# A change to a kernel

A Trainium2 kernel in raw Bass. Each change is traced through the code before it is run; then its result is given, and at the end why.

## The inputs

The reference program's inputs, by name, type and shape:

~~~text
L0_attn_x: float32 [2, 1024, 128]
L0_attn_Wq: float32 [128, 128]
L0_attn_bq: float32 [128]
L0_attn_Wk: float32 [128, 128]
L0_attn_bk: float32 [128]
L0_attn_Wv: float32 [128, 128]
L0_attn_bv: float32 [128]
L0_attn_Wa: float32 [16, 128]
L0_attn_ba: float32 [16]
L0_attn_Wb: float32 [16, 128]
L0_attn_bb: float32 [16]
L0_attn_conv_q: float32 [128, 1, 4]
L0_attn_conv_k: float32 [128, 1, 4]
L0_attn_conv_v: float32 [128, 1, 4]
L0_attn_Wo: float32 [128, 128]
L0_attn_bo: float32 [128]
L0_ffn_w_gate: float32 [352, 128]
L0_ffn_w_up: float32 [352, 128]
L0_ffn_w_down: float32 [128, 352]
L1_attn_Wqkv: float32 [128, 384]
L1_attn_bqkv: float32 [384]
L1_attn_Wproj: float32 [128, 128]
L1_attn_bproj: float32 [128]
L1_ffn_gate_w: float32 [128, 8]
L1_ffn_sh_gate: float32 [128, 256]
L1_ffn_sh_up: float32 [128, 256]
L1_ffn_sh_down: float32 [256, 128]
L1_ffn_rt_gate: float32 [8, 128, 256]
L1_ffn_rt_up: float32 [8, 128, 256]
L1_ffn_rt_down: float32 [8, 256, 128]
~~~

## The kernel

This version passes the check below. Parts that the changes do not touch are left out, as marked.

~~~python
import concourse.bass as bass
from concourse import mybir
from contextlib import ExitStack
F32 = mybir.dt.float32
BF16 = mybir.dt.bfloat16
I32 = mybir.dt.int32
ALU = mybir.AluOpType
ACT = mybir.ActivationFunctionType
AX = mybir.AxisListType
BATCH, SEQ, D = 2, 1024, 128
TOKENS = BATCH * SEQ
P = 128
TILES = TOKENS // P
# ... lines 14 to 21 left out
EXPERTS = 8
SLOTS = TILES + EXPERTS - 1
# ... lines 24 to 26 left out
class Chain:
    def __init__(self, eng, sem):
        self.eng, self.sem, self.n = eng, sem, 0
    def mark(self, instruction):
        instruction.then_inc(self.sem, 1)
        self.n += 1
        return self.n
    def link(self, instruction):
        self.mark(instruction)
        self.eng.wait_ge(self.sem, self.n)
class Kernel:
    def __init__(self, nc, ctx):
        self.nc, self.ctx, self.stage = nc, ctx, 0
        self.x = self.sb("residual", [P, TILES, D])
        self.stats = self.sb("ln_stats", [P, TILES, 6])
        self.eps = self.sb("ln_eps", [P, 1])
        self.ident = self.sb("ident", [P, P])
# ... lines 44 to 48 left out
    def tile_stats(self, first, count):
        for t in range(first, first + count):
            ins = self.nc.vector.bn_stats(self.stats[:, t, :], self.x[:, t, :])
        return ins
    def sb(self, name, shape, dt=F32, ctx=None):
        return (ctx or self.ctx).enter_context(self.nc.sbuf_tensor(name, shape, dt))
    def ps(self, name, shape, dt=F32, ctx=None):
        return (ctx or self.ctx).enter_context(self.nc.psum_tensor(name, shape, dt))
    def sem(self, name):
        if self.stage_sems is None:
            return self.ctx.enter_context(self.nc.semaphore(name))
        self.stage_sems.append(self.nc.alloc_semaphore(name=name))
        return self.stage_sems[-1]
# ... lines 62 to 68 left out
def keep_busy(k, bank, count):
    for _ in range(count):
        k.nc.tensor.matmul(bank, k.ident[:, :], k.ident[:, :].unsqueeze(1).to_broadcast([P, BANK // P, P]), start=True, stop=True)
class Norm:
    def __init__(self, k, tag, ctx, xn=None):
        self.k, self.nc = k, k.nc
        self.stats = k.stats
# ... lines 76 to 99 left out
    def on_vector_apply(self, dve, at=0, count=TILES):
# ... lines 101 to 107 left out
    def __init__(self, k, tag, width, ctx, spare=None):
# ... lines 109 to 111 left out
        self.scale = k.sb(f"q_scale{tag}", [P, 2, self.nb], ctx=ctx)
# ... lines 113 to 121 left out
    def on_vector(self, ch, src, slot, s_y, halves=False):
        nc, xs, magic = self.nc, self.xs[:, :], self.magic[:, slot, :]
        ch.link(nc.vector.tensor_reduce(self.amax, self.blocks(src), AX.X, ALU.max, apply_absolute_value=True))
# ... lines 125 to 132 left out
        at = [self.half(s) for s in range(2)]
# ... lines 134 to 136 left out
    def on_gpsimd_round(self, slot, at=slice(None)):
# ... lines 138 to 144 left out
class Prepare:
# ... lines 146 to 164 left out
    def on_gpsimd(self, pool):
# ... lines 166 to 168 left out
        nc.gpsimd.affine_select(out=k.ident[:, :], in_=k.ident[:, :], compare_op=ALU.not_equal, fill=1.0,
                                base=0, pattern=[[-1, P]], channel_multiplier=1).then_inc(k.s_ident, 1)
# ... lines 171 to 176 left out
        nc, ch = self.nc, Chain(dve, self.s_dve)
# ... lines 178 to 202 left out
def fp4_ffn(k, tag, a, moe=None, delta=None, causal=None):
# ... lines 204 to 209 left out
    with ExitStack() as ctx:
# ... lines 211 to 218 left out
        gu = k.ps(f"gu{tag}", [P, 2, 2, BANK], ctx=ctx)
# ... lines 220 to 228 left out
        with nc.Block() as block:
# ... lines 230 to 305 left out
            def _(pe):
# ... lines 307 to 353 left out
                def project_last(s):
# ... lines 355 to 357 left out
                    for t, (o, n) in enumerate(KT):
                        ins = nc.tensor.matmul(y[:, s, 0:D], hqT[0:n, s, t, :], k.down_wT[0:n, t, :], start=False, stop=(t == len(KT) - 1),
                                               skip_group_check=True)
# ... lines 361 to 435 left out
HEADS = 16
DH = D // HEADS
TAPS = 4
CHUNK = 32
CHUNKS = SEQ // CHUNK
NC = BATCH * CHUNKS
PAIRS = CHUNK // 2
NORM_EPS = 1e-6
class Delta:
# ... lines 445 to 448 left out
        self.ones = k.sb("ones", [P, 1], ctx=ctx)
        self.pick = k.sb("pick", [P, DH, P], ctx=ctx)
        self.place = k.sb("place", [P, DH, P], ctx=ctx)
# ... lines 452 to 471 left out
    def on_gpsimd(self, pool):
# ... lines 473 to 478 left out
        nc.gpsimd.affine_select(out=heads(self.same_head), in_=heads(self.same_head), compare_op=ALU.is_ge, fill=0.0, base=0,
                                pattern=[[-DH, HEADS], [0, DH]], channel_multiplier=1).then_inc(self.s_mask, 1)
        pool.wait_ge(self.s_mask, 3)
        nc.gpsimd.affine_select(out=heads(self.same_head), in_=heads(self.same_head), compare_op=ALU.is_ge, fill=0.0,
                                base=DH - 1, pattern=[[DH, HEADS], [0, DH]], channel_multiplier=-1).then_inc(self.s_mask, 1)
# ... lines 484 to 524 left out
def delta_front(k, delta, kT, decay, nab, bv, qpad, qdiag, xnT):
# ... lines 526 to 528 left out
    GROUP = BANK // P
# ... lines 530 to 741 left out
def delta_scan(k, delta, hist, qT, kT, decay, nab, bv, s1, qpad, qdiag, xnT):
# ... lines 743 to 748 left out
    UNIT = BANK // 2
    with ExitStack() as ctx:
# ... lines 751 to 768 left out
        s_prod, s_sum, s_u, s_y, s_w, s_o1, s_o2, s_dec, s_added, s_state, s_kept = (
# ... lines 770 to 781 left out
        with nc.Block() as block:
# ... lines 783 to 912 left out
            def _(dve):
# ... lines 914 to 919 left out
                def weights(kind, p):
# ... lines 921 to 925 left out
                    if kind == OWN:
                        u = sums[:, kind, 2]
                        nc.vector.tensor_tensor(u, sums[:, kind, 1], bv[:, two, :], ALU.add).then_inc(s_ub, 1)
# ... lines 929 to 932 left out
                    nc.vector.tensor_tensor(wt[:, kind, 2, :], u[:, 1, :], wt[:, kind, 0, :], ALU.add).then_inc(s_w[kind], 1)
# ... lines 934 to 941 left out
                def join_through(p):
                    dve.wait_ge(s_o2[THROUGH], p + 1)
                    dve.wait_ge(s_added[THROUGH], p + 1)
                    nc.vector.tensor_tensor(hist[:, THROUGH, p], decayed[:, THROUGH], outer2[:, THROUGH], ALU.add).then_inc(s_state[THROUGH], 1)
# ... lines 946 to 967 left out
                nc.vector.tensor_scalar(delta.q_norm[:, 1, :], delta.q_norm[:, 0, :], NORM_EPS, None, ALU.add).then_inc(s_qn, 1)
                dve.wait_ge(s_qn, 1)
                nc.vector.reciprocal(delta.q_scale[:, :], delta.q_norm[:, 1, :])
def delta_starts(k, delta, hist, first, qT, qa, decay, s1, qw, z, zT, za, zw, spare):
# ... lines 972 to 977 left out
    with ExitStack() as ctx:
        ends = spare[:, 0:2 * BATCH * CHUNKS * DH // NC, :].rearrange("p t n -> p (t n)").rearrange(
# ... lines 980 to 982 left out
        S = k.sb("S", [P, 2, BATCH, P], ctx=ctx)
        psR = k.ps("psR", [P, 2, BANK // P, P], ctx=ctx)
        psS = k.ps("psS", [P, 2, BANK // P, P], ctx=ctx)
        s_qa = k.sem("s_qa")
        s_ends, s_fin, s_chain, s_R, s_T, s_S, s_z, s_cleared, s_early = (
            k.sem(n) for n in ("s_ends", "s_fin2", "s_chain", "s_R", "s_T", "s_S", "s_z", "s_first_cleared", "s_early"))
        by_chunk = hist[:, :, LAST].rearrange("p k e (b n) -> p k b n e", b=BATCH)
        with nc.Block() as block:
            @block.gpsimd
            def _(pool):
# ... lines 993 to 997 left out
                for kind in range(2):
                    nc.gpsimd.tensor_copy(ends[:, :, kind].rearrange("p n b e -> p b n e"), by_chunk[:, kind]).then_inc(s_ends, 1)
# ... lines 1000 to 1039 left out
            def _(dve):
# ... lines 1041 to 1047 left out
                for c in range(CHUNKS - 1):
# ... lines 1049 to 1053 left out
                    nc.vector.tensor_tensor(R[:, (c + 1) % 2], psR[:, c % 2, 0:BATCH],
                                            delta.same_head[:, :].unsqueeze(1).to_broadcast([P, BATCH, P]), ALU.mult).then_inc(s_R, 1)
# ... lines 1056 to 1059 left out
            def _(act):
                def spread(c):
# ... lines 1062 to 1068 left out
                    else:
                        for kind in range(2):
                            nc.scalar.copy(fin[:, c % RING, kind].rearrange("p b (h e) -> p b h e", e=DH),
                                           by_chunk[:, kind, :, c, :].unsqueeze(2).to_broadcast([P, BATCH, HEADS, DH])).then_inc(s_fin, 1)
                spread(0)
                spread(1)
                for c in range(CHUNKS):
# ... lines 1076 to 1080 left out
                    nc.scalar.copy(S[:, c % 2], psS[:, c % 2, 0:BATCH]).then_inc(s_S, 1)
                    if c - CHUNKS // 2 - 3 in EARLY_Z:
                        act.wait_ge(s_z, CHUNKS // 2)
                        nc.scalar.copy(*z_group(z, zT, c - CHUNKS // 2 - 3)).then_inc(s_early, 1)
def z_group(z, zT, c):
    at = slice(c * BANK // CHUNK, (c + 1) * BANK // CHUNK)
    return (zT[:, :, at].rearrange("p t n -> p n t"), z[:, c * BANK:(c + 1) * BANK].rearrange("p (n t) -> p n t", t=CHUNK))
def z_scaled(pool, k, zT, za, zw, decay, w1, c):
    at = slice(c * BANK // CHUNK, (c + 1) * BANK // CHUNK)
# ... lines 1090 to 1094 left out
def delta_out(k, delta, hist, first, z, kT, decay, w1, qw, zT, za, zw, oT, spare):
# ... lines 1096 to 1103 left out
    with ExitStack() as ctx:
        ps = k.ps("out_ps", [P, NB, 2, PAIRS, PERB], ctx=ctx)
        through = k.sb("through", [P, 2, LAST, DH, PERB], ctx=ctx)
        extra = spare[:, 0:8, :].rearrange("p t n -> p (t n)").rearrange("p (a q n) -> p a q n", a=2, q=PAIRS)
        s_joined = k.sem("s_joined")
        s_res, s_z, s_za, s_first, s_weighed, s_ready, s_dots, s_extra, s_o, s_copied, s_y = (
            k.sem(n) for n in ("s_dres", "s_zcopied", "s_za", "s_first", "s_weighed", "s_ready", "s_dots", "s_extra", "s_o", "s_ocopied", "s_y"))
# ... lines 1111 to 1115 left out
        with nc.Block() as block:
# ... lines 1117 to 1123 left out
            def _(pe):
# ... lines 1125 to 1134 left out
                def add_extra(n):
                    c = ORDER[n]
                    pe.wait_ge(s_extra, n + 1)
                    nc.tensor.matmul(ps[:, c, 0], k.ident[:, :], extra[:, n % 2], start=False, stop=True).then_inc(s_o, 1)
# ... lines 1139 to 1167 left out
            def _(dve):
                for n, c in enumerate(ORDER):
# ... lines 1170 to 1177 left out
                    nc.vector.tensor_tensor(first[:, 1:, :, at], first[:, 1:, :, at], through[:, n % 2], ALU.add).then_inc(s_joined, 1)
                    nc.vector.tensor_tensor(late, late, spread(by_pair(zT[:, :, :])[:, :, 1, at], PAIRS), ALU.mult).then_inc(s_weighed, 1)
                    if n >= 1:
                        dve.wait_ge(s_weighed, n + 1)
                        nc.vector.tensor_tensor(hist[:, 0, :, :, at], hist[:, 0, :, :, at], late, ALU.add).then_inc(s_ready, 1)
# ... lines 1183 to 1186 left out
                    nc.vector.tensor_tensor(extra[:, n % 2, 0], extra[:, n % 2, 0], za[:, 0, at], ALU.add).then_inc(s_extra, 1)
                for n, c in enumerate(ORDER):
                    dve.wait_ge(s_y, n + 1)
                    for t in range(PER_TILE * c, PER_TILE * (c + 1)):
                        ins = nc.vector.scalar_tensor_tensor(k.x[:, t, :], z[:, t * P:(t + 1) * P], delta.q_scale[:, t:t + 1], k.x[:, t, :],
                                                             ALU.mult, ALU.add)
                    ins.then_inc(s_res, 1)
                    dve.wait_ge(s_res, n + 1)
                    k.tile_stats(PER_TILE * c, PER_TILE)
            @block.scalar
            def _(act):
                for c in LATE_Z:
                    nc.scalar.copy(*z_group(z, zT, c)).then_inc(s_z, 1)
                for n, c in enumerate(ORDER):
                    act.wait_ge(s_o, n + 1)
                    to = oT[:, c * BANK:(c + 1) * BANK].rearrange("p (n q t) -> p t q n", t=2, q=PAIRS)
                    for t in range(2):
                        ins = nc.scalar.copy(to[:, t], ps[:, c, t])
# ... lines 1205 to 1210 stand in the diff
        self.shared_gu = k.sb("m_shared_gu", [P, 2, INNER], ctx=ctx)
        self.shared_down = k.sb("m_shared_down", [P, HALVES, D], ctx=ctx)
        self.gu = k.sb("m_gu", [P, EXPERTS, 2 * INNER], ctx=ctx)
        self.down = k.sb("m_down", [P, EXPERTS, HALVES * D], ctx=ctx)
        self.not_yet = k.sb("m_not_yet", [P, P], ctx=ctx)
# ... lines 1216 to 1225 stand in the diff
        self.s_w, self.s_c = k.sem("s_mw"), k.sem("s_mc")
        self.LOADS = 7
    def on_sync(self, k, sp, w):
# ... lines 1229 to 1232 left out
        for m, name in enumerate(("rt_gate", "rt_up")):
            sp.dma_start(self.gu[:, :, m * INNER:(m + 1) * INNER], w[name].rearrange("e p i -> p e i")).then_inc(self.s_w, 16)
        sp.dma_start(self.down[:, :, :].rearrange("p e (t c) -> p e t c", c=D),
# ... lines 1236 to 1250 stand in the diff
    return dram.rearrange("(p t) c -> p t c", t=TILES)
def moe_ffn(k, moe, rows_dram, result_dram, tag, out=None):
    nc = k.nc
    NB = TOKENS // BANK
    GROUP = BANK // P
    ET = [P, EXPERTS, TILES]
    with ExitStack() as ctx:
        f = lambda name, shape, dt=F32: k.sb(f"{name}{tag}", shape, dt, ctx=ctx)
        ln = Norm(k, tag, ctx)
        xnT = f("xnT", [P, TOKENS])
        xs = f("xs", [P, TILES, D])
# ... lines 1262 to 1276 stand in the diff
        rowsT, silu, h, hT = f("rowsT", [P, 2, P]), f("r_silu", [P, 2, INNER]), f("r_h", [P, 2, INNER]), f("r_hT", [P, 2, INNER])
        back = f("back", [P, TILES, D])
        bank = k.ps(f"m_bank{tag}", [P, 8, BANK], ctx=ctx)
        shared_gu = bank[:, 0:4, :].rearrange("p (h m) c -> p h m c", m=2)
        shared_y = bank[:, 4:6, :]
        logits, counts, numbers = bank[:, 6, :], bank[:, 7, :], bank[:, 6, 0:2 * SLOTS]
        gu, tph, y, tpx = bank[:, 0:2, :], bank[:, 2:4, :], bank[:, 4:6, :], bank[:, 6:8, :]
        names = ("s_ndve", "s_ntp", "s_xnT", "s_lg", "s_top", "s_score", "s_hot", "s_cnt", "s_rdve", "s_xs", "s_kept", "s_slot", "s_number", "s_lane",
                 "s_found", "s_filled", "s_source", "s_target", "s_which", "s_sgu", "s_ssilu", "s_sh", "s_sy", "s_sres")
        (s_ndve, s_tp, s_xnT, s_lg, s_top, s_score, s_hot, s_cnt, s_dve, s_xs, s_kept, s_slot, s_number, s_lane, s_found, s_filled, s_source,
# ... lines 1287 to 1292 stand in the diff
        within, totals = (counts[:, n * BANK // 2:n * BANK // 2 + TILES * EXPERTS].rearrange("p (e t) -> p e t", t=TILES) for n in range(2))
# ... lines 1294 to 1299 stand in the diff
                for g in range(NB):
                    sp.wait_ge(s_xs, GROUP * (g + 1))
                    sp.dma_start(by_partition(rows_dram)[:, GROUP * g:GROUP * (g + 1), :], xs[:, GROUP * g:GROUP * (g + 1), :]).then_inc(s_kept, 16)
                sp.wait_ge(s_stored, 16 * SLOTS)
                for g in range(4):
                    sp.dma_start(back[:, 4 * g:4 * g + 4, :], by_partition(result_dram[0:TOKENS, :])[:, 4 * g:4 * g + 4, :]).then_inc(s_back[g], 16)
                if out is not None:
                    for g in range(4):
                        sp.wait_ge(s_added, g + 1)
                        sp.dma_start(out.rearrange("b (t p) c -> p (b t) c", p=P)[:, 4 * g:4 * g + 4, :], k.x[:, 4 * g:4 * g + 4, :]
                                     ).then_inc(s_out, 16)
# ... lines 1311 to 1319 stand in the diff
                    nc.gpsimd.indirect_dma_start(out=rows[:, j, :], out_offset=None, in_=rows_dram[:, :],
                                                 in_offset=bass.IndirectOffsetOnAxis(ap=source[:, j:j + 1], axis=0)).then_inc(s_rows[j], 16)
                pool.wait_ge(s_target, 1)
                for j in range(SLOTS):
                    pool.wait_ge(s_res, j + 1)
                    nc.gpsimd.indirect_dma_start(out=result_dram[:, :],
                                                 out_offset=bass.IndirectOffsetOnAxis(ap=target[:, j:j + 1], axis=0),
                                                 in_=results[:, j, :], in_offset=None).then_inc(s_stored, 16)
            @block.tensor
            def _(pe):
                def turn(g):
                    for t in range(GROUP * g, GROUP * (g + 1)):
                        pe.wait_ge(ln.s_xn, t + 1)
                        ins = nc.tensor.transpose(shared_gu[:, g // 2, g % 2, (t % GROUP) * P:(t % GROUP + 1) * P], ln.xn[:, t, :], k.ident[:, :])
                    ins.then_inc(s_tp, 1)
                def route(g):
                    pe.wait_ge(s_xnT, g + 1)
                    for t in range(GROUP * g, GROUP * (g + 1)):
                        ins = nc.tensor.matmul(logits[:, t * EXPERTS:(t + 1) * EXPERTS], xnT[:, t * P:(t + 1) * P],
                                               moe.router[:, :], start=True, stop=True)
                    ins.then_inc(s_lg, 1)
                def count():
                    pe.wait_ge(s_hot, 1)
                    hot = flat(onehot[:, :, :])
                    for n, to in enumerate((moe.not_yet, moe.ones)):
                        ins = nc.tensor.matmul(counts[:, n * BANK // 2:n * BANK // 2 + TILES * EXPERTS], to[:, :], hot, start=True, stop=True)
                    ins.then_inc(s_cnt, 1)
# ... lines 1347 to 1354 stand in the diff
                    return nc.tensor.matmul(shared_gu[:, half, m, :], moe.shared_gu[:, m, half * P:(half + 1) * P],
                                            xnT[:, c * BANK:(c + 1) * BANK], start=True, stop=True)
                def shared_gate_up(c, half):
# ... lines 1358 to 1362 left out
                def shared_project(c):
# ... lines 1364 to 1366 left out
                    for t in range(GROUP):
                        for half in range(HALVES):
                            ins = nc.tensor.matmul(shared_y[:, c % 2, t * D:(t + 1) * D], shared_hT[:, half, t * P:(t + 1) * P],
                                                   moe.shared_down[:, half, :], start=(half == 0), stop=(half == HALVES - 1))
                    ins.then_inc(s_sy, 1)
                def to_columns(j):
# ... lines 1373 to 1377 left out
                    nc.tensor.transpose(tpx[:, j % 2, 0:P], rows[:, j, :], k.ident[:, :]).then_inc(s_tx, 1)
                def gate_up(j):
                    pe.wait_ge(s_xT, j + 1)
                    if j >= 2:
                        pe.wait_ge(s_h, j - 1)
                    else:
                        pe.wait_ge(s_sh, HALVES * NB)
                    nc.tensor.matmul(gu[:, j % 2, :], rowsT[:, j % 2, :], moe.gu[:, bass.ds(owner[j], 1), :],
                                     start=True, stop=True).then_inc(s_gu, 1)
                def turn_h(j):
                    pe.wait_ge(s_h, j + 1)
                    if j >= 2:
                        pe.wait_ge(s_hT, j - 1)
                    for t in range(HALVES):
                        ins = nc.tensor.transpose(tph[:, j % 2, t * P:(t + 1) * P], h[:, j % 2, t * P:(t + 1) * P], k.ident[:, :])
                    ins.then_inc(s_th, 1)
                def down(j, e):
                    pe.wait_ge(s_hT, j + 1)
                    if j >= 2:
                        pe.wait_ge(s_res, j - 1)
                    else:
                        pe.wait_ge(s_sres, NB - 1 + j)
                    for t in range(HALVES):
                        ins = nc.tensor.matmul(y[:, j % 2, 0:D], hT[:, j % 2, t * P:(t + 1) * P],
                                               moe.down[:, bass.ds(e, 1), t * D:(t + 1) * D], start=(t == 0), stop=(t == HALVES - 1))
                    ins.then_inc(s_y, 1)
                def expert_of(j):
                    return pe.value_load(which[0:1, j:j + 1], min_val=0, max_val=EXPERTS - 1)
                keep_busy(k, shared_y[:, 0, :], 2)
                turn(0)
                turn(1)
                pe.wait_ge(moe.s_w, moe.LOADS * 16)
# ... lines 1410 to 1433 left out
                for j in range(SLOTS):
                    if j + 1 < SLOTS:
                        gate_up(j + 1)
                    if j + 2 < SLOTS:
                        to_columns(j + 2)
                        owner[j + 2] = expert_of(j + 2)
                    if j >= 1:
                        down(j - 1, owner.pop(j - 1))
# ... lines 1442 to 1449 stand in the diff
                    act.wait_ge(s_tx, j + 1)
                    if j >= 2:
                        act.wait_ge(s_gu, j - 1)
                    nc.scalar.copy(rowsT[:, j % 2, :], tpx[:, j % 2, 0:P]).then_inc(s_xT, 1)
                def hidden_columns(j):
# ... lines 1455 to 1457 left out
                    nc.scalar.copy(hT[:, j % 2, :], tph[:, j % 2, 0:INNER]).then_inc(s_hT, 1)
# ... lines 1459 to 1465 left out
                for g in range(NB):
                    act.wait_ge(s_tp, g + 1)
                    nc.scalar.copy(xnT[:, g * BANK:(g + 1) * BANK], shared_gu[:, g // 2, g % 2, :]).then_inc(s_xnT, 1)
# ... lines 1469 to 1473 left out
                shared_act(1)
                act.wait_ge(s_score, 1)
                for t in range(TILES):
# ... lines 1477 to 1483 stand in the diff
                columns(1)
                for j in range(SLOTS):
                    act.wait_ge(s_gu, j + 1)
                    if j >= 2:
                        act.wait_ge(s_h, j - 1)
                    nc.scalar.activation(silu[:, j % 2, :], gu[:, j % 2, 0:INNER], ACT.Silu).then_inc(s_silu, 1)
# ... lines 1490 to 1495 stand in the diff
                def shared_hidden(n):
                    dve.wait_ge(s_ssilu, n + 1)
                    if n >= 2:
# ... lines 1499 to 1501 left out
                def shared_residual(c):
                    dve.wait_ge(s_sy, c + 1)
                    xr = k.x[:, GROUP * c:GROUP * (c + 1), :].rearrange("p t c -> p (t c)")
                    nc.vector.scalar_tensor_tensor(xr, shared_y[:, c % 2, :], 0.5, xr, ALU.mult, ALU.add).then_inc(s_sres, 1)
                def chosen_expert():
                    dve.wait_ge(s_lg, NB)
                    nc.vector.tensor_reduce(top[:, :], te, AX.X, ALU.max).then_inc(s_top, 1)
                    dve.wait_ge(s_top, 1)
                    ch.link(nc.vector.tensor_tensor(eq[:, :, :], te, wide(top[:, :], [P, TILES, EXPERTS]), ALU.is_equal))
                    ch.link(nc.vector.tensor_tensor(ordered[:, :, :], eq[:, :, :],
                                                    moe.falling[:, :].unsqueeze(1).to_broadcast([P, TILES, EXPERTS]), ALU.mult))
                    ch.link(nc.vector.tensor_reduce(first[:, :], ordered[:, :, :], AX.X, ALU.max))
                    nc.vector.tensor_tensor(by_tile(onehot), ordered[:, :, :], wide(first[:, :], [P, TILES, EXPERTS]),
                                            ALU.is_equal).then_inc(s_hot, 1)
                def sorted_place():
# ... lines 1517 to 1542 stand in the diff
                    dve.wait_ge(s_filled, 1)
                    nc.vector.tensor_scalar(source[:, :], filled[:, :], -1.0, 0.0, ALU.add, ALU.max).then_inc(s_source, 1)
                def targets():
# ... lines 1546 to 1559 stand in the diff
                chosen_expert()
                for n in range(HALVES):
                    shared_hidden(n)
                sorted_place()
# ... lines 1564 to 1573 left out
                for j in range(SLOTS):
                    dve.wait_ge(s_silu, j + 1)
                    if j >= 2:
                        dve.wait_ge(s_th, j - 1)
                    nc.vector.tensor_tensor(h[:, j % 2, :], silu[:, j % 2, :], gu[:, j % 2, INNER:2 * INNER], ALU.mult).then_inc(s_h, 1)
                    if j >= 2:
                        result(j - 2)
# ... lines 1581 to 1593 stand in the diff
STORED = (((0, 2), (1, 3)), ((0, 3), (0, 1)))
GATHERED = (((0, 2), (0, 4)), ((2, 4), (0, 4)))
ROWS = [[slot for first, end in ranges for slot in range(first, end)] for ranges in STORED]
ORDER = [[rows[n] for first, end in ranges for n in range(first, end)] for rows, ranges in zip(ROWS, GATHERED)]
# ... lines 1598 to 1600 left out
SCALE = float(DH) ** -0.5
# ... lines 1602 to 1625 left out
    at, out = 0, []
# ... lines 1627 to 1631 left out
def half_of(u, half):
    out = []
    for j, par, f, o, n in pieces_of(u)[1]:
        low, high = (0, BANK) if half is None else (half * BANK // 2, (half + 1) * BANK // 2)
        low, high = max(o, low), min(o + n, high)
# ... lines 1637 to 1655 left out
def ring_table():
# ... lines 1657 to 1663 left out
    place = {x: n for n, x in enumerate(order)}
    return {x: (n % SLOTS_ST, order[n - SLOTS_ST] if n >= SLOTS_ST else None) for x, n in place.items()}
class CausalWeights:
    LOADS = 6
    def __init__(self, k, ctx):
# ... lines 1669 to 1671 left out
        self.wide = k.sb("c_wide", [P, 2, D], ctx=ctx)
        self.s_w = k.sem("s_cw")
    def on_sync(self, sp, w):
# ... lines 1675 to 1677 left out
        sp.dma_start(self.wide[:, 0, :], w["bqkv"][2 * D:].rearrange("(a n) -> a n", a=1).to_broadcast([P, D])).then_inc(self.s_w, 16)
        sp.dma_start(self.wide[:, 1, :], w["bproj"].rearrange("(a n) -> a n", a=1).to_broadcast([P, D])).then_inc(self.s_w, 16)
        sp.dma_start(self.proj[:, :], w["wproj"]).then_inc(self.s_w, 16)
def causal_attention(k, weights, parts_dram, tag="_c"):
# ... lines 1682 to 1686 left out
    with ExitStack() as ctx:
# ... lines 1688 to 1690 left out
        wqkv, wp, bias, wide = weights.qkv, weights.proj, weights.bias, weights.wide
# ... lines 1692 to 1704 left out
        ones = k.sb("c_ones", [PARTS, SEQ], BF16, ctx=ctx)
# ... lines 1706 to 1714 left out
        bank = k.ps("c_bank", [P, 8, BANK], ctx=ctx)
# ... lines 1716 to 1718 left out
        (s_ldve, s_t, s_xT, s_qk, s_hi, s_rest, s_mid, s_lo, s_v, s_vcopy, s_set, s_fill, s_bias, s_ones, s_fresh) = (
            k.sem(n) for n in ("s_cldve", "s_ct", "s_cxT", "s_qk", "s_hi", "s_rest", "s_mid", "s_lo", "s_v",
                               "s_vcopy", "s_cset", "s_cfill", "s_cbias", "s_cones", "s_cfresh"))
        s_out = k.sem("s_parts")
        s_gat = [k.sem(f"s_gather{g}") for g in range(len(GROUPS))]
        (s_mx, s_nm, s_neg, s_split, s_ms, s_tm, s_tme, s_row, s_st, s_pt, s_mk, s_av, s_ot, s_den, s_rec, s_bc, s_yn,
         s_y) = (
            k.sem(n) for n in ("s_mx", "s_nm", "s_neg", "s_split", "s_ms", "s_tm", "s_tme", "s_row", "s_st", "s_pt",
                               "s_mk", "s_av", "s_ot", "s_den", "s_crec", "s_bc", "s_yn", "s_cy"))
        s_yt = [k.sem("s_yt0"), k.sem("s_yt1")]
        s_sum = k.sem("s_csum")
# ... lines 1730 to 1738 left out
        def first_head(eng, m, b):
            eng.wait_ge(s_lo, 4 * b + m + 3)
            o = HALFP * b
            for slot in ORDER[m]:
                eng.dma_start((QA, KA)[m][o:o + DH, 0, :], parts[0:P:HEADS, m, slot, b * SEQ:(b + 1) * SEQ]).then_inc(s_gat[0], 16)
# ... lines 1744 to 1757 left out
        with nc.Block() as block:
            @block.sync
            def _(sp):
                sp.wait_ge(s_ones, 1)
                for b in range(BATCH):
                    o = HALFP * b + MAXROW
                    sp.dma_start(KA[o:o + PARTS, :, :], ones[:, :].unsqueeze(1).to_broadcast([PARTS, HEADS, SEQ])).then_inc(s_fill, 16)
# ... lines 1765 to 1806 left out
            def _(pool):
                nc.gpsimd.memset(ones[:, :], 1.0).then_inc(s_ones, 1)
# ... lines 1809 to 1820 left out
                for n, base in enumerate((0, HALFP, -HALFP)):
                    nc.gpsimd.affine_select(out=shifted[:, n, :], in_=zb[:, :], compare_op=ALU.not_equal, fill=1.0, base=base,
                                            pattern=[[-1, P]], channel_multiplier=1).then_inc(s_set, 1)
                    nc.gpsimd.affine_select(out=shifted[:, 3 + n, :], in_=zb[:, :], compare_op=ALU.is_ge, fill=MASKED, base=base,
                                            pattern=[[-1, P]], channel_multiplier=1).then_inc(s_set, 1)
# ... lines 1826 to 1834 left out
                def add_bias():
                    pool.wait_ge(s_w, 6 * 16)
                    pool.wait_ge(ln.s_xn, TILES)
                    nc.gpsimd.tensor_tensor(k.x[:, :, :], k.x[:, :, :], wide[:, 1, :].unsqueeze(1).to_broadcast([P, TILES, D]),
                                            ALU.add).then_inc(s_bias, 1)
                def split(h):
# ... lines 1841 to 1848 left out
                    nc.gpsimd.tensor_tensor(q[:, :, 0, :], nm, z, ALU.add).then_inc(s_split, 1)
                    pool.wait_ge(s_split, 4 * h + 2)
                    nc.gpsimd.tensor_tensor(lf, nm, q[:, :, 0, :], ALU.subtract).then_inc(s_split, 1)
                    pool.wait_ge(s_split, 4 * h + 3)
                    nc.gpsimd.tensor_tensor(q[:, :, 1, :], lf, z, ALU.add).then_inc(s_split, 1)
                    pool.wait_ge(s_split, 4 * h + 4)
                    nc.gpsimd.tensor_tensor(q[:, :, 2, :], lf, q[:, :, 1, :], ALU.subtract).then_inc(s_ms, 1)
                def causal(u):
                    _, pieces = pieces_of(u)
                    starts = [pieces[m][3] + P * (PLACE[pieces[m][0]] // 2 - pieces[m][2]) for m in MASKS[u % NST]]
                    if starts:
                        pool.wait_ge(s_pt, u + 1)
                        for n, at in enumerate(starts):
                            diag = PT[:, u % PRING, :, at:at + P]
                            ins = nc.gpsimd.affine_select(out=diag, in_=diag, compare_op=ALU.is_ge, fill=0.0, base=0,
                                                          pattern=[[0, BATCH], [1, P]], channel_multiplier=-1)
# ... lines 1865 to 1875 left out
            def _(dve):
# ... lines 1877 to 1879 left out
                def low(n):
                    dve.wait_ge(s_mid, n + 1)
                    hi, mid, lo = SLOT[n % 2]
                    nc.vector.tensor_tensor(part(n, lo), rest[:, n % RING, :], part(n, mid),
                                            ALU.subtract).then_inc(s_lo, 1)
                for n in range(NQK):
# ... lines 1886 to 1889 left out
                    nc.vector.scalar_tensor_tensor(rest[:, n % RING, :], bank[:, 4 + n % RING, :], bias[:, m:m + 1],
                                                   part(n, SLOT[m][0]), ALU.add, ALU.subtract).then_inc(s_rest, 1)
# ... lines 1892 to 1895 left out
                for g in range(4):
                    dve.wait_ge(s_v, g + 1)
                    b, j0 = g * 4 // QT, g * 4 % QT
                    nc.vector.tensor_tensor(V[:, b, j0:j0 + 4, :, 0:DH], bank[:, g, :].rearrange("p (j h d) -> p j h d", j=4, d=DH),
                                            wide[:, 0, :].rearrange("p (h d) -> p h d", d=DH).unsqueeze(1).to_broadcast([P, 4, HEADS, DH]),
                                            ALU.add).then_inc(s_vcopy, 1)
# ... lines 1902 to 1976 left out
            def _(pe):
# ... lines 1978 to 2008 left out
                def max_item(m):
# ... lines 2010 to 2015 left out
                    for n, end in zip(starts, starts[1:] + [HALFQ]):
                        i, spot = blocks[n]
# ... lines 2018 to 2101 left out
def build_program(nc, a, out):
    with ExitStack() as ctx:
# ... lines 2104 to 2112 left out
        moe = Moe(k, ctx)
# ... lines 2114 to 2149 left out
~~~

## The check

Each version is built for the chip and then run in the instruction-level simulator with its race detector on. The run must end, and the outputs must be finite and agree with the reference within bounds. A version can fail by a data race, a semaphore race, a deadlock, NaN or inf, wrong values, a read of memory that it has not written, or a refusal by the build. The simulator fills memory that was never written with NaN and refuses most reads of bytes that still belong to an earlier tile.

## Change 1, to the kernel above

~~~diff
--- before.py
+++ after.py
@@ -1205,6 +1205,9 @@
                     ins.then_inc(s_copied, 1)
 INNER = 256
 HALVES = INNER // P
+UNIT = 1.0 / P
+BELOW_HALF = 255.0 / 512.0
+TO_WHOLE = 1.5 * 2.0 ** 23
 class Moe:
     def __init__(self, k, ctx):
         self.router = k.sb("m_router", [P, EXPERTS], ctx=ctx)
@@ -1216,10 +1219,11 @@
         self.going = k.sb("m_going", [P, EXPERTS, TILES], ctx=ctx)
         self.ones = k.sb("m_ones", [P, P], ctx=ctx)
         self.falling = k.sb("m_falling", [P, EXPERTS], ctx=ctx)
-        self.full = k.sb("m_full", [P, TILES], ctx=ctx)
+        self.to_whole = k.sb("m_to_whole", [P, EXPERTS], ctx=ctx)
+        self.bounds = k.sb("m_bounds", [P, EXPERTS + 1], ctx=ctx)
         self.slot = k.sb("m_slot", [P, SLOTS], ctx=ctx)
-        self.edge = k.sb("m_edge", [P, SLOTS], ctx=ctx)
-        self.lane = k.sb("m_lane", [P, P], BF16, ctx=ctx)
+        self.slots = k.sb("m_slots", [P, SLOTS, TILES], BF16, ctx=ctx)
+        self.lanes = k.sb("m_lanes", [P, P, TILES], BF16, ctx=ctx)
         self.spare = k.sb("m_spare", [P, SLOTS], ctx=ctx)
         self.row = k.sb("m_row", [P, 1], ctx=ctx)
         self.ordinal = k.sb("m_ordinal", [P, TILES], BF16, ctx=ctx)
@@ -1236,15 +1240,22 @@
                      w["rt_down"].rearrange("e (t p) c -> p e t c", p=P)).then_inc(self.s_w, 16)
     def on_gpsimd(self, k, pool):
         nc = k.nc
-        nc.gpsimd.memset(self.ones[:, :], 1.0)
+        nc.gpsimd.memset(self.ones[:, :], UNIT)
+        nc.gpsimd.memset(self.to_whole[:, :], -TO_WHOLE)
+        nc.gpsimd.memset(self.bounds[:, :], 0.0)
         nc.gpsimd.memset(self.not_yet[:, :], 0.0).then_inc(self.s_c, 1)
         nc.gpsimd.memset(self.going[:, :, :], 1.0).then_inc(self.s_c, 1)
         pool.wait_ge(self.s_c, 2)
-        nc.gpsimd.affine_select(out=self.not_yet[:, :], in_=self.not_yet[:, :], compare_op=ALU.is_gt, fill=-1.0,
+        nc.gpsimd.affine_select(out=self.not_yet[:, :], in_=self.not_yet[:, :], compare_op=ALU.is_gt, fill=-UNIT,
                                 base=0, pattern=[[1, P]], channel_multiplier=-1)
         nc.gpsimd.memset(self.going[:, :, 0:1].rearrange("p e t -> p (e t)"), 0.0)
-        for t, base, step, by_partition in ((self.falling, EXPERTS, -1, 0), (self.full, 0, P, 0), (self.slot, 0, 1, 0), (self.edge, 0, P, 0),
-                                            (self.lane, 0, 1, 0), (self.spare, TOKENS + 1, P, 1), (self.row, 0, 1, TILES), (self.ordinal, 1, 1, 0)):
+        for t, base, step in ((self.slots, 0, 1), (self.lanes, -255, 4)):
+            ins = nc.gpsimd.iota(t[:, :, :], pattern=[[step, t.shape[1]], [0, TILES]], base=base, channel_multiplier=0,
+                                 allow_small_or_imprecise_dtypes=True)
+        ins.then_inc(self.s_c, 1)
+        pool.wait_ge(self.s_c, 3)
+        nc.gpsimd.tensor_scalar(self.lanes[:, :, :], self.lanes[:, :, :], 1.0 / 512.0, None, ALU.mult)
+        for t, base, step, by_partition in ((self.falling, EXPERTS, -1, 0), (self.slot, 0, 1, 0), (self.spare, TOKENS + 1, P, 1), (self.row, 0, 1, TILES), (self.ordinal, 1, 1, 0)):
             nc.gpsimd.iota(t[:, :], pattern=[[step, t.shape[1]]], base=base, channel_multiplier=by_partition,
                            allow_small_or_imprecise_dtypes=True)
 def by_partition(dram):
@@ -1262,15 +1273,15 @@
         shared_silu, shared_hT = f("sh_silu", [P, 2, BANK]), f("sh_hT", [P, 2, BANK])
         top, score, first, spot = (f(n, [P, TILES]) for n in ("top", "score", "first", "spot"))
         eq, ordered = f("eq", [P, TILES, EXPERTS]), f("ordered", [P, TILES, EXPERTS])
-        onehot, upto, rank, place, picked, more = (f(n, ET) for n in ("onehot", "upto", "rank", "place", "picked", "more"))
-        needed, ends, begins = (f(n, [P, EXPERTS]) for n in ("needed", "ends", "begins"))
+        onehot, upto, rank, place, picked = (f(n, ET) for n in ("onehot", "upto", "rank", "place", "picked"))
+        needed, ends, begins = f("needed", [P, EXPERTS]), moe.bounds[:, 1:], moe.bounds[:, 0:EXPERTS]
         ended = f("ended", [P, SLOTS, EXPERTS])
         owner, owner2 = f("owner", [P, SLOTS]), f("owner2", [P, SLOTS])
         which = f("which", [P, SLOTS], I32)
-        low, high, whole = f("low", [P, TILES]), f("high", [P, TILES]), f("whole", [P, TILES], I32)
-        in_slot = f("in_slot", [P, TILES, SLOTS])
-        number = f("number", [P, TILES, 2, SLOTS], BF16)
-        in_lane = f("in_lane", [P, TILES, P], BF16)
+        low, high = f("low", [P, TILES], BF16), f("high", [P, TILES], BF16)
+        in_slot = f("in_slot", [P, SLOTS, TILES], BF16)
+        number = f("number", [P, 2, SLOTS, TILES], BF16)
+        in_lane = f("in_lane", [P, P, TILES], BF16)
         filled, vacant = f("filled", [P, SLOTS]), f("vacant", [P, SLOTS])
         source, target = f("source", [P, SLOTS], I32), f("target", [P, SLOTS], I32)
         rows, results = f("rows", [P, SLOTS, D]), f("results", [P, SLOTS, D])
@@ -1287,6 +1298,7 @@
          s_target, s_which, s_sgu, s_ssilu, s_sh, s_sy, s_sres) = (k.sem(f"{n}{tag}") for n in names)
         names = ("s_added", "s_tx", "s_xT", "s_rgu", "s_rsilu", "s_rh", "s_th", "s_hT", "s_ry", "s_rres", "s_stored", "s_out")
         s_added, s_tx, s_xT, s_gu, s_silu, s_h, s_th, s_hT, s_y, s_res, s_stored, s_out = (k.sem(f"{n}{tag}") for n in names)
+        s_measured = k.sem(f"s_measured{tag}")
         s_rows = [k.sem(f"s_rows{j}{tag}") for j in range(SLOTS)]
         s_back = [k.sem(f"s_back{n}{tag}") for n in range(4)]
         te = logits[:, 0:TILES * EXPERTS].rearrange("p (t e) -> p t e", e=EXPERTS)
@@ -1294,6 +1306,7 @@
         flat = lambda ap: ap.rearrange("p e t -> p (e t)")
         by_tile = lambda t: t[:, :, :].rearrange("p e t -> p t e")
         wide = lambda t, shape: t.unsqueeze(2).to_broadcast(shape)
+        group_of_x = lambda g: k.x[:, 4 * g:4 * g + 4, :].rearrange("p t c -> p (t c)")
         with nc.Block() as block:
             @block.sync
             def _(sp):
@@ -1311,9 +1324,6 @@
                     sp.wait_ge(s_out, 4 * 16)
             @block.gpsimd
             def _(pool):
-                pool.wait_ge(s_slot, 1)
-                nc.gpsimd.tensor_tensor(number[:, :, 1, :], in_slot[:, :, :], wide(moe.ordinal[:, :], [P, TILES, SLOTS]), ALU.mult
-                                        ).then_inc(s_number, 1)
                 pool.wait_ge(s_kept, 16 * NB)
                 pool.wait_ge(s_source, 1)
                 for j in range(SLOTS):
@@ -1347,8 +1357,8 @@
                 def token_numbers():
                     pe.wait_ge(s_number, 2)
                     for t in range(TILES):
-                        pe.wait_ge(s_lane, t // GROUP + 1)
-                        ins = nc.tensor.matmul(numbers, in_lane[:, t, :], number[:, t].rearrange("p a s -> p (a s)"),
+                        pe.wait_ge(s_lane, t // (TILES // 2) + 1)
+                        ins = nc.tensor.matmul(numbers, in_lane[:, :, t], number[:, :, :, t].rearrange("p a s -> p (a s)"),
                                                start=(t == 0), stop=(t == TILES - 1))
                     ins.then_inc(s_found, 1)
                 def shared_product(c, half, m):
@@ -1442,8 +1452,17 @@
                     turn_h(j)
                 down(SLOTS - 1, owner.pop(SLOTS - 1))
                 if out is None:
+                    pe.wait_ge(s_h, SLOTS)
+                    pe.wait_ge(s_hT, SLOTS)
+                    for g in range(4):
+                        nc.tensor.matmul(bank[:, g, :], k.ident[:, :], group_of_x(g), start=True, stop=False, skip_group_check=True)
+                    pe.wait_ge(s_res, SLOTS)
                     pe.wait_ge(s_stored, 16 * SLOTS)
-                    keep_busy(k, gu[:, 0, :], 5)
+                    keep_busy(k, bank[:, 4, :], 3)
+                    for g in range(4):
+                        pe.wait_ge(s_back[g], 16)
+                        nc.tensor.matmul(bank[:, g, :], k.ident[:, :], back[:, 4 * g:4 * g + 4, :].rearrange("p t c -> p (t c)"),
+                                         start=False, stop=True, skip_group_check=True).then_inc(s_added, 1)
             @block.scalar
             def _(act):
                 def columns(j):
@@ -1477,7 +1496,7 @@
                     nc.scalar.activation(xs[:, t, :], ln.xn[:, t, :], ACT.Identity, scale=score[:, t:t + 1]).then_inc(s_xs, 1)
                 shared_act(2)
                 act.wait_ge(s_slot, 1)
-                nc.scalar.activation(number[:, :, 0, :], in_slot[:, :, :], ACT.Identity, scale=moe.row[:, 0:1]).then_inc(s_number, 1)
+                nc.scalar.activation(number[:, 0], in_slot[:, :, :], ACT.Identity, scale=moe.row[:, 0:1]).then_inc(s_number, 1)
                 for n in range(HALVES + 1, NB * HALVES):
                     shared_act(n)
                 columns(0)
@@ -1490,6 +1509,10 @@
                     if j + 2 < SLOTS:
                         columns(j + 2)
                     hidden_columns(j)
+                if out is None:
+                    for g in range(4):
+                        act.wait_ge(s_measured, g + 1)
+                        nc.scalar.copy(group_of_x(g), bank[:, g, :])
             @block.vector
             def _(dve):
                 ch = Chain(dve, s_dve)
@@ -1517,26 +1540,24 @@
                     dve.wait_ge(s_cnt, 1)
                     dve.wait_ge(s_hot, 1)
                     ch.link(nc.vector.tensor_tensor_scan(flat(upto[:, :, :]), flat(moe.going[:, :, :]), flat(totals), 0.0, ALU.mult, ALU.add))
+                    ch.link(nc.vector.tensor_scalar(needed[:, :], upto[:, :, TILES - 1], BELOW_HALF, TO_WHOLE, ALU.add, ALU.add))
                     ch.mark(nc.vector.tensor_tensor(rank[:, :, :], upto[:, :, :], within, ALU.add))
-                    ch.link(nc.vector.tensor_tensor(more[:, :, :], wide(upto[:, :, TILES - 1], ET),
-                                                    moe.full[:, :].unsqueeze(1).to_broadcast(ET), ALU.is_gt))
-                    ch.link(nc.vector.tensor_reduce(needed[:, :], more[:, :, :], AX.X, ALU.add))
-                    ch.link(nc.vector.tensor_tensor_scan(ends[:, :], moe.ones[:, 0:EXPERTS], needed[:, :], 0.0, ALU.mult, ALU.add))
-                    ch.link(nc.vector.tensor_tensor(begins[:, :], ends[:, :], needed[:, :], ALU.subtract))
-                    ch.link(nc.vector.scalar_tensor_tensor(place[:, :, :], wide(begins[:, :], ET), float(P), rank[:, :, :], ALU.mult, ALU.add))
+                    ch.link(nc.vector.tensor_tensor_scan(ends, needed[:, :], moe.to_whole[:, :], 0.0, ALU.add, ALU.add))
+                    ch.link(nc.vector.scalar_tensor_tensor(place[:, :, :], wide(begins, ET), -BELOW_HALF, rank[:, :, :], ALU.add, ALU.add))
                     ch.link(nc.vector.tensor_tensor(picked[:, :, :], place[:, :, :], onehot[:, :, :], ALU.mult))
                     ch.link(nc.vector.tensor_reduce(spot[:, :], by_tile(picked), AX.X, ALU.add))
                 def slot_and_lane():
-                    ch.link(nc.vector.tensor_copy(whole[:, :], spot[:, :]))
-                    ch.link(nc.vector.tensor_scalar(whole[:, :], whole[:, :], -P, None, ALU.bitwise_and))
-                    ch.link(nc.vector.tensor_copy(high[:, :], whole[:, :]))
+                    ch.link(nc.vector.tensor_scalar(high[:, :], spot[:, :], TO_WHOLE, -TO_WHOLE, ALU.add, ALU.add))
+                    nc.vector.tensor_tensor(in_slot[:, :, :], moe.slots[:, :, :], high[:, :].unsqueeze(1).to_broadcast([P, SLOTS, TILES]),
+                                            ALU.is_equal).then_inc(s_slot, 1)
                     ch.link(nc.vector.tensor_tensor(low[:, :], spot[:, :], high[:, :], ALU.subtract))
-                    nc.vector.tensor_tensor(in_slot[:, :, :], wide(high[:, :], [P, TILES, SLOTS]),
-                                            moe.edge[:, :].unsqueeze(1).to_broadcast([P, TILES, SLOTS]), ALU.is_equal).then_inc(s_slot, 1)
-                    for t in range(TILES):
-                        ins = nc.vector.tensor_scalar(in_lane[:, t, :], moe.lane[:, :], low[:, t:t + 1], None, ALU.is_equal)
-                        if t % GROUP == GROUP - 1:
-                            ins.then_inc(s_lane, 1)
+                    dve.wait_ge(s_slot, 1)
+                    nc.vector.tensor_tensor(number[:, 1], in_slot[:, :, :], moe.ordinal[:, :].unsqueeze(1).to_broadcast([P, SLOTS, TILES]),
+                                            ALU.mult).then_inc(s_number, 1)
+                    for g in range(2):
+                        at = slice(g * TILES // 2, (g + 1) * TILES // 2)
+                        nc.vector.tensor_tensor(in_lane[:, :, at], moe.lanes[:, :, at], low[:, at].unsqueeze(1).to_broadcast(
+                            [P, P, TILES // 2]), ALU.is_equal).then_inc(s_lane, 1)
                 def sources():
                     dve.wait_ge(s_found, 1)
                     nc.vector.tensor_reduce(filled[:, :], numbers.rearrange("p (a s) -> p s a", a=2), AX.X, ALU.add).then_inc(s_filled, 1)
@@ -1546,14 +1567,14 @@
                     ch.link(nc.vector.scalar_tensor_tensor(vacant[:, :], filled[:, :], 0.0, moe.spare[:, :], ALU.is_equal, ALU.mult))
                     nc.vector.scalar_tensor_tensor(target[:, :], filled[:, :], -1.0, vacant[:, :], ALU.add, ALU.add).then_inc(s_target, 1)
                 def slot_experts():
-                    ch.link(nc.vector.tensor_tensor(ended[:, :, :], ends[:, :].unsqueeze(1).to_broadcast([P, SLOTS, EXPERTS]),
+                    ch.link(nc.vector.tensor_tensor(ended[:, :, :], ends.unsqueeze(1).to_broadcast([P, SLOTS, EXPERTS]),
                                                     wide(moe.slot[:, :], [P, SLOTS, EXPERTS]), ALU.is_le))
                     ch.link(nc.vector.tensor_reduce(owner[:, :], ended[:, :, :], AX.X, ALU.add))
                     ch.link(nc.vector.tensor_scalar(owner2[:, :], owner[:, :], EXPERTS - 1.0, None, ALU.min))
                     nc.vector.tensor_copy(which[:, :], owner2[:, :]).then_inc(s_which, 1)
                 def result(j):
                     dve.wait_ge(s_y, j + 1)
-                    nc.vector.tensor_copy(results[:, j, :], y[:, j % 2, 0:D]).then_inc(s_res, 1)
+                    nc.vector.tensor_scalar(results[:, j, :], y[:, j % 2, 0:D], 0.5, None, ALU.mult).then_inc(s_res, 1)
                 ln.on_vector_stats(Chain(dve, s_ndve))
                 ln.on_vector_rstd(dve)
                 ln.on_vector_apply(dve)
@@ -1581,13 +1602,15 @@
                 result(SLOTS - 2)
                 result(SLOTS - 1)
                 for g in range(4):
-                    dve.wait_ge(s_back[g], 16)
-                    xr = k.x[:, 4 * g:4 * g + 4, :].rearrange("p t c -> p (t c)")
-                    nc.vector.scalar_tensor_tensor(xr, back[:, 4 * g:4 * g + 4, :].rearrange("p t c -> p (t c)"), 0.5, xr,
-                                                   ALU.mult, ALU.add).then_inc(s_added, 1)
                     if out is None:
                         dve.wait_ge(s_added, g + 1)
-                        k.tile_stats(4 * g, 4)
+                        for t in range(4 * g, 4 * g + 4):
+                            ins = nc.vector.bn_stats(k.stats[:, t, :], bank[:, g, (t % 4) * D:(t % 4 + 1) * D])
+                        ins.then_inc(s_measured, 1)
+                    else:
+                        dve.wait_ge(s_back[g], 16)
+                        nc.vector.tensor_tensor(group_of_x(g), group_of_x(g), back[:, 4 * g:4 * g + 4, :].rearrange("p t c -> p (t c)"),
+                                                ALU.add).then_inc(s_added, 1)
 QT = SEQ // P
 PARTS = 3
 SLOT = ((1, 0, 2), (0, 2, 1))
~~~

### Trace

1. Hunks in order.
- Constants UNIT=1/128, BELOW_HALF=255/512, TO_WHOLE=1.5·2^23.
- Moe buffers: `full`, `edge`, `lane` go. `to_whole`, `bounds`, `slots` (bf16 [P,23,16]) and `lanes` (bf16 [P,128,16]) come.
- `on_gpsimd`: scaled `ones` and `not_yet`, a third `s_c` increment, an in-place scale of `lanes`.
- moe_ffn buffers: `ends`/`begins` are views of `bounds`; `low`, `high`, `in_slot` are bf16; `number` and `in_lane` have tiles innermost.
- `s_measured` and `group_of_x` are new.
- Pool loses its `number` multiply, along with its `s_slot` wait.
- PE: `s_lane` at t//8+1, strided operands, and a tail that sums x and back in banks 0-3.
- ACT: `number[:, 0]`, and a tail copying banks to k.x.
- DVE: new slot arithmetic, the `number[:, 1]` multiply, two `in_lane` halves, 0.5 in `result`, bn_stats from PSUM.

2. Pool constants. The memsets of `not_yet` and `going` bring `s_c` to 2, and `wait_ge(self.s_c, 2)` precedes the affine_select and the memset of going's first column. The `slots` iota, then the `lanes` iota, which carries the increment to 3, precede the wait for 3 and the in-place multiply. The multiply touches only `lanes`, so the slots iota needs no wait. The third increment is issued after the wait for 2, so it cannot satisfy that one. Readers of the constants sit in the later moe_ffn block. The call of `on_gpsimd` is left out, but the old iotas were unmarked in the same way, and the new writes stand before those unmarked iotas in the same method.

3. Is `not_yet` right? The selector is i-p > 0, which keeps 0; otherwise -1/128. As lhsT, output row m gets -(number of k>=m)/128. `totals` is count/128. The scan restarts at t=0 since going is 0 there. `rank` = inclusive total minus tokens at or after m, which is the count before, over 128. For the first token of an expert it gives 0. Powers of two keep it exact.

4. Rounding of `needed`: count/128 + 255/512, then + 12582912, where fp32 spacing is 1. Count 0: 0.498 gives 0. Count 1: 0.506 gives 1. Count 128: 1.498 gives 1. Count 129: 1.506 gives 2. Count 2048: 16.498 gives 16. That is the ceiling, offset by TO_WHOLE.

5. Scan for `ends`: the printed scan over `going` and `totals` fixes the form (data0 op0 state) op1 data1. So state = (needed + state) - TO_WHOLE: with ceilings 2, 3 it yields 2, 5. All integers are below 2^24 and exact. `begins` is bounds[:, 0:8]; who writes column 0? `nc.gpsimd.memset(self.bounds[:, :], 0.0)`, and the scan writes only columns 1 to 8. The exclusive prefix is right, on a repeated call as well.

6. Chain ordering. upto is linked, needed linked, `rank` only marked, then `ends` linked: its wait value counts rank's mark too. `place` therefore finds rank and bounds finished. picked and spot are linked.

7. `spot` = begins + r/128 - 255/512. For lane 0 the fraction is -255/512, for lane 127 it is (508-255)/512 = 253/512; both lie strictly within a half of the slot integer. Adding and subtracting TO_WHOLE must round between the two operations; the Trainium skill's VectorE page gives FP32 internal compute, so `high` is the slot, 0 to 22, exact in bf16.

8. `low` is (4l-255)/512. Can bf16 hold it? The numerator is odd with magnitude at most 255, eight significant bits, which bf16 has. `lanes` is iota -255+4i, also at most 255 in magnitude, times 1/512, a power of two. Equality holds exactly for i=l: l=0 -255, l=64 1, l=127 253.

9. DVE waits: `high` is linked before `in_slot`; `in_slot` raises `s_slot`; `low` reads high and spot; `dve.wait_ge(s_slot, 1)` stands before the multiply reading in_slot. `low` is linked before `in_lane`. ACT waits `s_slot` for `number[:, 0]`. Each of ACT and DVE adds one to `s_number`, and PE waits for 2. The two halves of `number` are disjoint. Pool's removed wait covered only its removed multiply.

10. PE `token_numbers`: t=0 and 7 wait s_lane 1 (tiles 0-7), t=8 and 15 wait 2. `number[:, :, :, t]` has strides 368 and 16; 23·16 = 368, so "(a s)" merges to 46 columns. `in_lane[:, :, t]` is 128 columns at step 16, both bf16. Row is 16p, at most 2032 = 127·16, exact in bf16; ordinal is 1 to 16. Sum gives 16p+t+1, matching "(p t)". Bank 6 earlier held logits; their DVE reader is before DVE's s_number increment in queue order.

11. slot_experts uses `ends` as an AP, with `.unsqueeze(1)`; `wide(begins, ET)` also takes an AP. Units are now whole slots in both `ended` and `slot`. Fine.

12. PE tail, out None. Banks 0-1 are gu: last readers are ACT silu and the DVE multiply; the multiply waits s_silu, so s_h=23 covers both. Banks 2-3 are tph, read by ACT's copy; s_hT=23 covers it. Is k.x final? shared_residual is its writer, and `down(1)` waited s_sres >= NB. So the four start=True matmuls read settled data, 512 fp32 columns per bank.

13. Could keep_busy harm the open groups? It writes bank 4 with start=True; by the Trainium skill's PSUM page the bits cleared are those of that bank only. Bank 4's reader `result` is covered by s_res=23. Then `s_back[g]` gates back, and start=False adds to x. Bits in banks 0-3 remain set from the x matmuls.

14. Factor: `results` carries 0.5 now, stored, reloaded, added once. The else branch adds without 0.5. Both match x + 0.5·y.

15. Tail handoff: g=0: PE s_added=1, DVE bn_stats over bank 0, s_measured=1, ACT copies bank 0. Meanwhile PE writes bank 1 or DVE reads it: separate banks. g=3 ends at 4 and 4. The ACT write of k.x follows PE's read of k.x through s_added and s_measured. The last bn_stats carries the increment; VectorE is strict FIFO. The accumulated banks are finished and fp32 before these reads, and VectorE may read PSUM with its one tensor input. In the out branch SP still waits s_added from DVE before storing.

16. s_h and s_hT each reach 23 in the SLOTS loops, and s_res with the two `result` calls after DVE's loop, without needing the PE tail; s_stored needs s_res; s_back needs s_stored. No cycle.

17. Space: the persistent side gains 32+36+736+4096 and loses 64+92+256, about 4.5 KB per partition; moe_ffn's own side shrinks. The full total in the causal or delta stages cannot be formed, since those allocations are left out. The global name UNIT could be rebound only in unseen lines; the printed `UNIT = BANK // 2` is local to delta_scan.

18. Weighing: no fault follows from the printed lines. The riskiest new access is ACT overwriting k.x after PE read it; `act.wait_ge(s_measured, g + 1)` behind `dve.wait_ge(s_added, g + 1)` closes it. Remaining doubt is the unseen space total and operand rules for the new iota and strided forms. The version is expected to pass.

Verdict before the run: it passes the check (chance of passing: 85 in 100).

### Result

The version passed the check.

## Why change 1 passed

A near version failed with a data race:

~~~text
RaceCondition: Single-core race (core 0)
READ(needed_m1) without proper synchronization with prior op WRITE(needed_m1) which is DVE instruction #725, but this READ is only synchronized with DVE instructions through #724.
Prior Instruction I-5933 : DVE TensorScalarPtr wait:S[s_rdve_m1]>=4 out=[dt.float32@needed_m1_set:[[8, 128], [1, 8]]] in=[dt.float32@upto_m1_set+15:[[128, 128], [16, 8]], 0.498046875, 12582912] op0=AluOpType.add reverse0=False op1=AluOpType.add reverse1=False apply_transpose=False is_tensor_scalar_addr=False is_scalar_tensor_tensor=False is_tensor_tensor_scan=False negate_second_output=False  update:S[s_rdve_m1]++1
[cut]
~~~

From that version to this one:

~~~diff
--- before.py
+++ after.py
@@ -1299,4 +1299,5 @@
         names = ("s_added", "s_tx", "s_xT", "s_rgu", "s_rsilu", "s_rh", "s_th", "s_hT", "s_ry", "s_rres", "s_stored", "s_out")
         s_added, s_tx, s_xT, s_gu, s_silu, s_h, s_th, s_hT, s_y, s_res, s_stored, s_out = (k.sem(f"{n}{tag}") for n in names)
+        s_measured = k.sem(f"s_measured{tag}")
         s_rows = [k.sem(f"s_rows{j}{tag}") for j in range(SLOTS)]
         s_back = [k.sem(f"s_back{n}{tag}") for n in range(4)]
@@ -1511,5 +1512,5 @@
                 if out is None:
                     for g in range(4):
-                        act.wait_ge(s_added, g + 1)
+                        act.wait_ge(s_measured, g + 1)
                         nc.scalar.copy(group_of_x(g), bank[:, g, :])
             @block.vector
@@ -1540,5 +1541,5 @@
                     dve.wait_ge(s_hot, 1)
                     ch.link(nc.vector.tensor_tensor_scan(flat(upto[:, :, :]), flat(moe.going[:, :, :]), flat(totals), 0.0, ALU.mult, ALU.add))
-                    ch.mark(nc.vector.tensor_scalar(needed[:, :], upto[:, :, TILES - 1], BELOW_HALF, TO_WHOLE, ALU.add, ALU.add))
+                    ch.link(nc.vector.tensor_scalar(needed[:, :], upto[:, :, TILES - 1], BELOW_HALF, TO_WHOLE, ALU.add, ALU.add))
                     ch.mark(nc.vector.tensor_tensor(rank[:, :, :], upto[:, :, :], within, ALU.add))
                     ch.link(nc.vector.tensor_tensor_scan(ends, needed[:, :], moe.to_whole[:, :], 0.0, ALU.add, ALU.add))
@@ -1605,5 +1606,6 @@
                         dve.wait_ge(s_added, g + 1)
                         for t in range(4 * g, 4 * g + 4):
-                            nc.vector.bn_stats(k.stats[:, t, :], bank[:, g, (t % 4) * D:(t % 4 + 1) * D])
+                            ins = nc.vector.bn_stats(k.stats[:, t, :], bank[:, g, (t % 4) * D:(t % 4 + 1) * D])
+                        ins.then_inc(s_measured, 1)
                     else:
                         dve.wait_ge(s_back[g], 16)
~~~

The easiest place to break was the shortened chain in `sorted_place`. The `ends` scan reads `needed` two instructions after it is written, with `rank` between them. The line that holds it is `ch.link(nc.vector.tensor_scalar(needed[:, :], upto[:, :, TILES - 1], BELOW_HALF, TO_WHOLE, ALU.add, ALU.add))`.

Three links in `chosen_expert` and the `upto` link bring the chain to 4, matching the message's `wait:S[s_rdve_m1]>=4`. `needed` makes 5, and `link` then waits for 5 before `rank` and `ends` issue. With `ch.mark` nothing waits for 5 before `ends` issues; the next wait, for 7, comes after it. The message names the write as DVE instruction #725, with the read covered only through #724. The part shown does not print the reader; the scan into `ends` is the only instruction in the printed code that reads `needed`.

The deciding rule comes from the message and the Trainium skill's VectorE page: queue order and DRAIN do not make a same-engine read after write safe. That page also measured one intervening DVE op removing the staleness, and `rank` intervenes here. Harm from this missing wait on a chip is therefore unclear, and not run. The near version also let ACT's copy and DVE's `bn_stats` read the same PSUM bank with no order between them; the `s_measured` lines close that, and the message does not report it.

The trace in hindsight. The forecast was right. Step 6 decided it: "upto is linked, needed linked, `rank` only marked, then `ends` linked". It argued from this that `place` finds `rank` and `bounds` finished, but never said that the link on `needed` is what protects the `ends` scan, which is the fault of the near version. Step 2 rested on left-out lines for when `on_gpsimd` is called, and step 5 took the scan's operand order from the passing scan over `going`. The result settles both for the checker, as well as the space and operand doubts of steps 17 and 18.

To carry over. When a chain of dependent DVE instructions is shortened or reordered, check for each read that a wait covering its producer (on its increment or a later DVE compute instruction's), or an explicit drain, is issued before it. A `mark` adds to the count but waits for nothing, even with another instruction in between.
